# Attention steps split per engine and re-ordered into one table interleaved with the expert steps

A Trainium2 kernel in raw Bass, reviewed for correctness before it was run.

## The reference

~~~python
import numpy as np
import jax
import jax.numpy as jnp
def _softmax(x, axis=-1):
    return jax.nn.softmax(x, axis=axis)
def _gelu(x):
    return jax.nn.gelu(x, approximate=True)
def _silu(x):
    return jax.nn.silu(x)
def _sigmoid(x):
    return jax.nn.sigmoid(x)
def _layernorm(x, axis=-1, eps=1e-05):
    m = jnp.mean(x, axis=axis, keepdims=True)
    v = jnp.var(x, axis=axis, keepdims=True)
    return (x - m) / jnp.sqrt(v + eps)
def _scatter_add(tgt, idx, src, axis=0):
    return tgt.at[idx].add(src)
def _segment_sum(src, seg, n):
    return jax.ops.segment_sum(src, seg, n)
kernel_name = 'mk_adaln_d1_jaxref_r8_bed3bb'
def setup_inputs(seed: int=0):
    np.random.seed(seed)
    _w = jnp.asarray
    def _L0_attn_setup():
        import math
        import jax, jax.numpy as jnp
        import numpy as np
        B, S, D, H = (2, 256, 128, 16)
        HD = D // H
        key = jax.random.key(seed)
        k1, k2, k3 = jax.random.split(key, 3)
        h = jax.random.normal(k1, (B, S, D), dtype=jnp.float32)
        Wqvk = jax.random.normal(k2, (D, 3 * D), dtype=jnp.float32) * (1.0 / math.sqrt(D))
        Wo = jax.random.normal(k3, (D, D), dtype=jnp.float32) * (1.0 / math.sqrt(D))
        return {'h': h, 'Wqvk': Wqvk, 'Wo': Wo}
    _L0_attn_in = _L0_attn_setup()
    def _L0_ffn_setup():
        import jax, jax.numpy as jnp
        import numpy as np
        B, S, D = (2, 256, 128)
        E, H, K = (8, 704, 2)
        N_RESERVED = 4
        key = jax.random.key(seed)
        ks = jax.random.split(key, 5)
        scale = 0.02
        x = jax.random.normal(ks[0], (B, S, D), dtype=jnp.float32)
        gate_w = jax.random.normal(ks[1], (E, D), dtype=jnp.float32) * scale
        w1 = jax.random.normal(ks[2], (E, D, H), dtype=jnp.float32) * scale
        w3 = jax.random.normal(ks[3], (E, D, H), dtype=jnp.float32) * scale
        w2 = jax.random.normal(ks[4], (E, H, D), dtype=jnp.float32) * scale
        return {'x': x, 'gate_w': gate_w, 'w1': w1, 'w2': w2, 'w3': w3}
    _L0_ffn_in = _L0_ffn_setup()
    _L0_c = _w((lambda *s: np.random.randn(*s).astype(np.float32) * 0.05)(8, 128))
    _L0_wmod = _w((lambda *s: np.random.randn(*s).astype(np.float32) * 0.05)(128, 6 * 128) * 128 ** (-0.5))
    _d = {'L0_attn_h': _L0_attn_in['h'], 'L0_attn_Wqvk': _L0_attn_in['Wqvk'], 'L0_attn_Wo': _L0_attn_in['Wo'], 'L0_ffn_gate_w': _L0_ffn_in['gate_w'], 'L0_ffn_w1': _L0_ffn_in['w1'], 'L0_ffn_w2': _L0_ffn_in['w2'], 'L0_ffn_w3': _L0_ffn_in['w3'], 'L0_c': _L0_c, 'L0_wmod': _L0_wmod}
    _x0 = _d['L0_attn_h']
    _d['L0_attn_h'] = jax.random.normal(jax.random.fold_in(jax.random.key(seed), 1), (8, 256, 128), dtype=_x0.dtype)
    del _x0
    return _d
def reference(L0_attn_h, L0_attn_Wqvk, L0_attn_Wo, L0_ffn_gate_w, L0_ffn_w1, L0_ffn_w2, L0_ffn_w3, L0_c, L0_wmod):
    def _L0_attn_ref(h, Wqvk, Wo):
        import math
        import jax, jax.numpy as jnp
        import numpy as np
        B, S, D, H = (2, 256, 128, 16)
        HD = D // H
        b, s, d = h.shape
        qvk = (h @ Wqvk).reshape(b, s, 3, H, HD)
        q, v, k = (qvk[:, :, 0], qvk[:, :, 1], qvk[:, :, 2])
        scores = jnp.einsum('bshi,bthi->bsth', q, k)
        mask = jnp.where(jnp.arange(s)[None, :] > jnp.arange(s)[:, None], jnp.float32(-jnp.inf), jnp.float32(0.0))
        scores = scores + mask[None, :, :, None]
        scores = scores / math.sqrt(d)
        weights = jax.nn.softmax(scores, axis=2)
        wv = jnp.einsum('bsth,bthi->bshi', weights, v).reshape(b, s, d)
        return wv @ Wo
    def _L0_ffn_ref(x, gate_w, w1, w2, w3):
        import jax, jax.numpy as jnp
        import numpy as np
        B, S, D = (2, 256, 128)
        E, H, K = (8, 704, 2)
        N_RESERVED = 4
        b, s, d = x.shape
        T = b * s
        xf = x.reshape(T, d)
        logits = xf @ gate_w.T
        expert_ids = jnp.arange(E)
        logits = jnp.where(expert_ids[None, :] >= E - N_RESERVED, -jnp.inf, logits)
        weights = jax.nn.softmax(logits, axis=-1)
        top_w, top_idx = jax.lax.top_k(weights, K)
        top_w = top_w / jnp.sum(top_w, axis=-1, keepdims=True)
        cw = jnp.zeros((T, E), dtype=x.dtype).at[jnp.arange(T)[:, None], top_idx].add(top_w)
        h = jax.nn.silu(jnp.einsum('td,edh->teh', xf, w1)) * jnp.einsum('td,edh->teh', xf, w3)
        y = jnp.einsum('teh,ehd->ted', h, w2)
        out = jnp.einsum('te,ted->td', cw, y)
        return out.reshape(b, s, d)
    x = L0_attn_h
    mod = (_silu(L0_c) @ L0_wmod).reshape(L0_c.shape[0], 6, 1, -1)
    sa, ca, ga, sb, cb, gb = (mod[:, 0], mod[:, 1], mod[:, 2], mod[:, 3], mod[:, 4], mod[:, 5])
    ga = (2 * (ga >= 0) - 1) * jnp.maximum(jnp.abs(ga), 0.25)
    gb = (2 * (gb >= 0) - 1) * jnp.maximum(jnp.abs(gb), 0.25)
    h = _layernorm(x, axis=-1) * (1 + ca) + sa
    x = x + ga * _L0_attn_ref(h, L0_attn_Wqvk, L0_attn_Wo)
    h = _layernorm(x, axis=-1) * (1 + cb) + sb
    x = x + gb * _L0_ffn_ref(h, L0_ffn_gate_w, L0_ffn_w1, L0_ffn_w2, L0_ffn_w3)
    return x
_drawn_inputs = setup_inputs
def setup_inputs(seed=0):
    import zlib
    import numpy as np
    out = dict(_drawn_inputs(seed))
    spreads = {}
    factors = {'L0_ffn_gate_w': 8.0, 'L0_ffn_w1': 8.0, 'L0_ffn_w2': 8.0, 'L0_ffn_w3': 8.0}
    for name, (base, spread) in spreads.items():
        noise = np.random.default_rng([zlib.crc32(name.encode()), seed]).standard_normal(out[name].shape)
        drawn = base * np.exp(spread * noise) if base else spread * noise
        out[name] = jnp.asarray(drawn.astype(out[name].dtype))
    for name, factor in factors.items():
        out[name] = (out[name] * factor).astype(out[name].dtype)
    return out
~~~

## The kernel before

This version passed the check below.

Parts that the change does not touch are left out, as marked.

~~~python
import concourse.bass as bass
from concourse import mybir
from contextlib import ExitStack
def adaln_block_kernel(
    nc: bass.Bass,
    h: bass.AP,
    wqvk: bass.AP,
    wo: bass.AP,
    gate_w: bass.AP,
    w1: bass.AP,
    w2: bass.AP,
    w3: bass.AP,
    c: bass.AP,
    wmod: bass.AP,
    out: bass.AP,
):
    fp32, fp32r, bf16 = mybir.dt.float32, mybir.dt.float32r, mybir.dt.bfloat16
    ALU, ACT, AX = mybir.AluOpType, mybir.ActivationFunctionType, mybir.AxisListType
    NBATCH, SEQ, D = h.shape
    NMOD = wmod.shape[1] // D
    NEXP, _, HID = w1.shape
    OPEN = NEXP - 4
    HEADS = 16
    HD = D // HEADS
    SCORE_SCALE = float(D) ** -0.5
    LN_EPS = 1e-5
    GATE_FLOOR = 0.25
    MASKED = -1.0e30
    P = 128
    TILES = SEQ // P
    STRIP = 32
    GROUP = P // STRIP
    GROUPS = HEADS // GROUP
    REP = 3
    BANK = 512
    PAIRS = OPEN // 2
    FULL = HID // P
    HALF = HID - FULL * P
    assert 2 * HALF == P and SEQ == 2 * P
    UP = 2 * FULL + 1
    UNITS = PAIRS * UP
    LAG = 2
    SLOTS = 4
# ... lines 44 to 46 left out
    with ctx:
        def sb(name, shape, dt=fp32):
            return ctx.enter_context(nc.sbuf_tensor(name, shape, dt))
        def sem(name):
            return ctx.enter_context(nc.semaphore(name))
# ... lines 52 to 132 left out
        A = [ctx.enter_context(nc.psum_tensor(f"A{i}", [P, 2 * BANK], fp32)) for i in range(2)]
        T = ctx.enter_context(nc.psum_tensor("T", [P, BANK], fp32))
        G = ctx.enter_context(nc.psum_tensor("G", [P, BANK], fp32))
        U = ctx.enter_context(nc.psum_tensor("U", [P, BANK], fp32))
        Y = ctx.enter_context(nc.psum_tensor("Y", [P, BANK], fp32))
# ... lines 138 to 186 left out
        SETUP = 1
        N_A, N_T = 3 + 4 * GROUPS, 8 + GROUPS
        A_Q, A_K, A_S, A_E, A_O = 0, 1, 2, 2 + 2 * GROUPS, 2 + 4 * GROUPS
        (T_XN, T_V, T_MAX), T_PV = range(3), 3
        T_ATTN, T_WO, T_H2, T_LOGIT, T_SHARE = range(3 + GROUPS, 8 + GROUPS)
        G_USES = ([("share", 0), ("share", 1), ("share", OPEN)] + [("block", u) for u in range(FULL + 1)]
                  + [("share", 2)] + [("block", u) for u in range(FULL + 1, FULL + 4)] + [("share", OPEN + 1)]
                  + [("block", u) for u in range(FULL + 4, UP + 1)] + [("share", 3)]
                  + [("block", u) for u in range(UP + 1, UNITS)] + [("output", 0)])
        N_G = len(G_USES)
        LEAD = 20
        AFTER = [2, 3, 2, 1, 1, 1, 1, 1, 1, 1, 1, 2, 1, 1, 1, 1, 1, 1, 1, 1, 1, 1, 1, 1]
        assert PAIRS == 2 and FULL + 4 <= UP
        def attention_steps(cuts=()):
            S, E, W = "scores", "exps", "weigh"
            lots = [[("norm1",)], [("xnT",)], [("proj",)], [("v",), (S, 0, 0)]]
            lots += [[(S, n // 2, n % 2)] for n in range(1, 2 * GROUPS)]
            lots += [[("peaks",)], [(E, 0)], [(E, 1), (W, 0)], [(E, 2), (W, 1)], [(E, 3), (W, 2)], [(W, 3)],
                     [("back",)], [("attnT",)], [("wo",)], [("norm2",)], [("h2T",)], [("logits",)],
                     [("share",)]]
            return lots
        ATTENTION, EXPERTS = "attention", "experts"
        A_LOTS = attention_steps()
        EARLY = G_USES[:LEAD]
        LATE = G_USES[LEAD:]
        def merged():
            uses = [(EXPERTS, 1, use) for use in LATE] + [(EXPERTS, 0, use) for use in EARLY]
            order = []
            for lot, behind in zip(A_LOTS, AFTER):
                order += [(ATTENTION, -1, step) for step in lot]
                order += uses[:behind]
                del uses[:behind]
            assert not uses, uses
            return order
        MERGED = merged()
        FIRST = [(ATTENTION, step) for lot in A_LOTS for step in lot]
        for weight, behind in (("w2", ("back",)), ("w3", ("scores", 2, 0)), ("w1", ("proj",))):
            FIRST.insert(FIRST.index((ATTENTION, behind)) + 1, ("cut", weight))
        def run(eng, attention, experts, cut_weight=None):
            for part, step in FIRST:
                if part == ATTENTION:
                    attention(0, *step)
                elif cut_weight:
                    cut_weight(step)
            for part, back, step in MERGED:
                if part == ATTENTION:
                    attention(1, *step)
                elif back == 0:
                    experts(0, *step)
            with eng.Fori(1, NBATCH - 1) as b:
                for part, back, step in MERGED:
                    if part == ATTENTION:
                        attention(b + 1, *step)
                    else:
                        experts(b - back if back else b, *step)
            for b, uses in ((NBATCH - 2, LATE), (NBATCH - 1, G_USES)):
                for use in uses:
                    experts(b, *use)
        block = ctx.enter_context(nc.Block())
        def two_heads(n):
            return A[n % 2][:].rearrange("p (h i t) -> p h i t", h=2, i=TILES)
        def wait_apart(eng, s, value):
            eng.wait_ge(s, value)
            eng.sem_inc(waits_apart, 1)
        def unit_rows(w, raw, eng, s):
            n = 0
            for pair in range(PAIRS):
                e, u = 2 * pair, pair * UP
                flat = raw[:, u:u + UP, :].rearrange("p u f -> p (u f)")
                eng.dma_start(flat[:, 0:HID], w[e, :, :]).then_inc(s, 16)
                eng.dma_start(flat[:, HID:HID + HALF], w[e + 1, :, FULL * P:HID]).then_inc(s, 16)
                eng.dma_start(flat[:, HID + HALF:2 * HID], w[e + 1, :, 0:FULL * P]).then_inc(s, 16)
                n += 48
            return n
        W_IN = 48 * PAIRS
        @block.sync
        def _(sp):
            sp.dma_start(x_sb[:, 0:TILES, :],
                         h[0, :, :].rearrange("(t p) d -> p t d", p=P)).then_inc(x0_in, 16)
            sp.dma_start(wqvk_sb[:], wqvk).then_inc(attn_w_in, 16)
            sp.dma_start(wo_sb[:], wo).then_inc(attn_w_in, 16)
            sp.dma_start(x_sb[:, TILES:, :], h[1:, :, :].rearrange("b (t p) d -> p (b t) d", p=P)
                         ).then_inc(x_in, 16)
# ... lines 270 to 288 left out
        CUTS = {"w1": (w1_in, W_IN, w1_hi, w1_lo, 1), "w3": (w3_in, W_IN, w3_hi, w3_lo, 2),
                "w2": (w2_in, 64 * PAIRS, w2_hi, w2_lo, 3)}
        @block.gpsimd
        def _(pool):
# ... lines 293 to 320 left out
            def attention(b, part, *at):
# ... lines 322 to 326 left out
                elif part == "xnT":
                    pool.wait_ge(hi_ready, b + 1)
                    left(hT_lo[:], hT[:], hT_hi[:]).then_inc(lo_ready, 1)
                elif part == "exps":
                    g, = at
                    wait_apart(pool, a_read, SETUP + b * N_A + A_E + 2 * g + 2)
                    for pr in (probs0, probs1):
                        band = pr[:, g % 2, :, 0:P]
# ... lines 335 to 337 left out
                elif part == "h2T":
                    pool.wait_ge(h2_hi_ready, b + 1)
                    left(h2_lo[:, bass.ds(b * SEQ, SEQ)], h2[:],
                         h2_hi[:, bass.ds(b * SEQ, SEQ)]).then_inc(h2_cut, 1)
            def experts(b, part, n):
                if part == "share" and n < OPEN:
                    pool.wait_ge(xw_hi_ready, b * OPEN + n + 1)
                    left(xw_lo[:, n % 2, :], xw, xw_hi[:, n % 2, :]).then_inc(xw_cut, 1)
                elif part == "output" or part == "block" and n:
                    n = n - 1 if part == "block" else UNITS - 1
                    slot = n % SLOTS
                    pool.wait_ge(hid_hi_ready, b * UNITS + n + 1)
                    left(hid_lo[:, slot, :], hid[:, slot, :], hid_hi[:, slot, :]).then_inc(hid_cut, 1)
            def cut_weight(name):
                _, _, hi, lo, n = CUTS[name]
                pool.wait_ge(w_cut_hi, n)
                left(lo[:], w_raw, hi[:]).then_inc(w_cut, 1)
            run(pool, attention, experts, cut_weight)
        @block.scalar
        def _(act):
            act.dma_start(c_sb[:], c).then_inc(mod_in, 16)
            act.dma_start(gate_sb[:], gate_w[0:OPEN, :]).then_inc(mod_in, 16)
            act.dma_start(wmod_sb, wmod).then_inc(mod_in, 16)
            act.wait_ge(mod_in, 48)
            nc.scalar.activation(c_exp, c_sb[:], ACT.Exp, scale=-1.0).then_inc(setup_act, 1)
            act.wait_ge(wqk_step, 4)
            nc.scalar.activation(wqk_hi[:], wqk_f, ACT.Copy).then_inc(wqk_hi_ready, 1)
            def attention(b, part, *at):
                if part == "xnT":
                    act.wait_ge(t_read, SETUP + b * N_T + T_XN + 1)
                    nc.scalar.activation(hT_hi[:], hT[:], ACT.Copy).then_inc(hi_ready, 1)
                elif part == "proj":
                    act.wait_ge(a_written, b * N_A + A_Q + 1)
                    nc.scalar.activation(cut[:, 0, :, :], A[0][:].rearrange("p (g s) -> p g s", g=GROUPS),
                                         ACT.Copy).then_inc(cut_ready, 1)
                    act.wait_ge(a_written, b * N_A + A_K + 1)
                    for g in range(GROUPS):
                        last = nc.scalar.activation(cut[:, 1, g, :], A[1][:, g * SEQ:(g + 1) * SEQ],
                                                    ACT.Identity, bias=minus_row[:, g:g + 1])
                    last.then_inc(cut_ready, 1)
                elif part == "v":
                    act.wait_ge(t_written, b * N_T + T_V + 1)
                    nc.scalar.activation(v_ones[:, :, :, 0:HD].rearrange("p t h d -> p (t h) d"),
                                         T[:, 0:SEQ].rearrange("p (n d) -> p n d", d=HD),
                                         ACT.Copy).then_inc(t_read, 1)
                elif part == "exps":
                    g, = at
                    for hp in range(2):
                        n = A_E + 2 * g + hp
                        act.wait_ge(a_written, b * N_A + n + 1)
                        if g >= 2 and hp == 0:
                            act.wait_ge(t_written, b * N_T + T_PV + g - 1)
                        s, heads = two_heads(n), slice(2 * hp, 2 * hp + 2)
                        nc.scalar.activation(probs0[:, g % 2, heads, :], s[:, :, 0, :], ACT.Exp,
                                             scale=SCORE_SCALE)
                        nc.scalar.activation(probs1[:, g % 2, heads, :], s[:, :, 1, P:SEQ], ACT.Exp,
                                             scale=SCORE_SCALE).then_inc(a_read, 1)
                elif part == "weigh":
                    g, = at
                    act.wait_ge(t_written, b * N_T + T_PV + g + 1)
                    nc.scalar.activation(oT[:, g, :], T[:, 0:SEQ], ACT.Copy).then_inc(t_read, 1)
                elif part == "attnT":
                    act.wait_ge(t_written, b * N_T + T_ATTN + 1)
                    nc.scalar.activation(attnT[:], T[:, 0:SEQ], ACT.Copy).then_inc(t_read, 1)
                elif part == "h2T":
                    act.wait_ge(t_read, SETUP + b * N_T + T_H2 + 1)
                    nc.scalar.activation(h2_hi[:, bass.ds(b * SEQ, SEQ)], h2[:],
                                         ACT.Copy).then_inc(h2_hi_ready, 1)
                    nc.scalar.activation(h2T[:, bass.ds(b * SEQ, SEQ)], h2[:], ACT.Copy).then_inc(h2_kept, 1)
                elif part == "logits":
                    act.wait_ge(t_read, SETUP + b * N_T + T_LOGIT + 1)
                    nc.scalar.activation(prob[:], lshift[:], ACT.Exp).then_inc(prob_ready, 1)
            def experts(b, part, n):
                use = b * N_G + G_USES.index((part, n)) + 1
                if part == "share" and n < OPEN:
                    act.wait_ge(g_read, SETUP + use)
                    if n >= 2:
                        act.wait_ge(u_written, SETUP + b * UNITS + (FULL if n == 2 else UP))
                    nc.scalar.activation(xw_hi[:, n % 2, :], xw, ACT.Copy).then_inc(xw_hi_ready, 1)
                elif part == "share":
                    act.wait_ge(g_written, use)
                    nc.scalar.activation(pair_share, G[:, 0:SEQ], ACT.Copy).then_inc(g_read, 1)
                elif part == "block":
                    act.wait_ge(g_written, use)
                    nc.scalar.activation(th[:, n % 2, :], G[:, 0:SEQ], ACT.Tanh, scale=0.5).then_inc(tanh_done, 1)
                    round_hidden(b, n - 1)
                elif part == "output":
                    round_hidden(b, UNITS - 1)
            def round_hidden(b, n):
                if n < 0:
                    return
                act.wait_ge(u_read, SETUP + b * UNITS + n + 1)
                if n % UP == FULL:
                    act.wait_ge(scaled, b * PAIRS + n // UP + 1)
                if n >= SLOTS:
                    act.wait_ge(down_done, b * UNITS + n - SLOTS + 1)
                nc.scalar.activation(hid_hi[:, n % SLOTS, :], hid[:, n % SLOTS, :],
                                     ACT.Copy).then_inc(hid_hi_ready, 1)
            def cut_weight(name):
                s, full, hi, _, _ = CUTS[name]
                act.wait_ge(s, full)
                nc.scalar.activation(hi[:], w_raw, ACT.Copy).then_inc(w_cut_hi, 1)
            run(act, attention, experts, cut_weight)
        @block.tensor
        def _(pe):
            def cut_product(dst, w_hi, w_lo, x_hi, x_lo, start=True, stop=True):
                nc.tensor.matmul(dst, w_hi, x_hi, start=start, stop=False)
                nc.tensor.matmul(dst, w_hi, x_lo, start=False, stop=False)
                return nc.tensor.matmul(dst, w_lo, x_hi, start=False, stop=stop)
            pe.wait_ge(consts, 4)
            pe.wait_ge(mod_in, 48)
            nc.tensor.transpose(T[:, 0:OPEN], gate_sb[:], ident[0:OPEN, 0:OPEN]).then_inc(setup_pe, 1)
            pe.wait_ge(setup_dve, 3)
            nc.tensor.transpose(G[:, 0:NBATCH], c_silu, ident[0:NBATCH, 0:NBATCH]).then_inc(setup_pe, 1)
            pe.wait_ge(setup_dve, 4)
            for m in range(NMOD):
                last = nc.tensor.matmul(U[:, m * NBATCH:(m + 1) * NBATCH], wmod_sb[:, m * D:(m + 1) * D],
                                        cT[:], start=True, stop=True)
            last.then_inc(u_written, 1)
            for b in range(NBATCH):
                last = nc.tensor.matmul(A[0][:, b * D:(b + 1) * D], c_rows[:, b, :], wmod_sb[:, 2 * D:3 * D],
                                        start=True, stop=True)
            last.then_inc(setup_pe, 1)
            pe.wait_ge(attn_w_in, 32)
            def attention(b, part, *at):
                def t_free(n):
                    pe.wait_ge(t_read, SETUP + b * N_T + n)
                def a_free(n):
                    pe.wait_ge(a_read, SETUP + b * N_A + max(n - 1, 0))
                def transposed(src, t):
                    for i in range(TILES):
                        last = nc.tensor.transpose(T[:, i * P:(i + 1) * P], src(i), ident[:])
                    last.then_inc(t_written, 1)
                if part == "xnT":
                    pe.wait_ge(xn_ready, b * 2 + 1)
                    t_free(T_XN)
                    transposed(lambda i: xn[:, 0, i, :], T_XN)
                elif part == "proj":
                    pe.wait_ge(lo_ready, b + 1)
                    pe.wait_ge(wqk_ready, 1)
                    for n in (A_Q, A_K):
                        a_free(n)
                        for g in range(GROUPS):
                            cols = slice(g * P, (g + 1) * P)
                            last = cut_product(A[n][:, g * SEQ:(g + 1) * SEQ], wqk_hi[:, n, cols],
                                               wqk_lo[:, n, cols], hT_hi[:], hT_lo[:])
                        last.then_inc(a_written, 1)
                elif part == "v":
                    t_free(T_V)
                    for i in range(TILES):
                        last = nc.tensor.matmul(T[:, i * P:(i + 1) * P], hT[:, i * P:(i + 1) * P],
                                                wqvk_sb[:, D:2 * D], start=True, stop=True)
                    last.then_inc(t_written, 1)
                elif part == "scores":
                    g, hp = at
                    n = A_S + 2 * g + hp
                    a_free(n)
                    if n == A_S:
                        pe.wait_ge(a_read, SETUP + b * N_A + 2)
                    dst = two_heads(n)
                    for k in range(2):
# ... lines 499 to 501 left out
                    for i in range(TILES):
                        for k in range(2):
                            rows = slice((2 * hp + k) * STRIP, (2 * hp + k + 1) * STRIP)
                            last = nc.tensor.matmul(dst[:, k, i, :], q_rows[rows, g, i * P:(i + 1) * P],
                                                    k_rows[rows, g, :], start=False, stop=True,
                                                    skip_group_check=True)
                    last.then_inc(a_written, 1)
                elif part == "peaks":
                    pe.wait_ge(a_read, SETUP + b * N_A + A_E)
                    t_free(T_MAX)
                    transposed(lambda i: peak[:, i, :, :].rearrange("p j r -> p (j r)"), T_MAX)
# ... lines 513 to 527 left out
                elif part == "weigh":
# ... lines 529 to 534 left out
                    for j in range(GROUP):
                        last = nc.tensor.matmul(T[j * STRIP:(j + 1) * STRIP, P:SEQ],
                                                v_ones[:, 1, g * GROUP + j, :], probs1[:, g % 2, j, :],
                                                start=False, stop=True)
                    last.then_inc(t_written, 1)
                elif part == "back":
                    a_free(A_O)
                    t_free(T_ATTN)
                    for i in range(TILES):
                        for g in range(GROUPS):
                            last = nc.tensor.transpose(A[0][:, i * BANK + g * P:i * BANK + (g + 1) * P],
                                                       oT[:, g, i * P:(i + 1) * P], ident[:])
                    last.then_inc(a_written, 1)
                elif part == "attnT":
                    pe.wait_ge(a_read, SETUP + b * N_A + N_A)
                    transposed(lambda i: attn[:, i, :, :].rearrange("p h d -> p (h d)"), T_ATTN)
                elif part == "wo":
                    t_free(T_WO)
                    for i in range(TILES):
                        last = nc.tensor.matmul(T[:, i * D:(i + 1) * D], attnT[:, i * P:(i + 1) * P],
                                                wo_gated[:, bass.ds(b, 1), :].rearrange("p a d -> p (a d)"),
                                                start=True, stop=True)
                    last.then_inc(t_written, 1)
                elif part == "h2T":
                    pe.wait_ge(xn_ready, b * 2 + 2)
                    transposed(lambda i: xn[:, 1, i, :], T_H2)
                elif part == "logits":
                    t_free(T_LOGIT)
                    for i in range(TILES):
                        last = nc.tensor.matmul(T[:, i * OPEN:(i + 1) * OPEN], h2[:, i * P:(i + 1) * P],
                                                gate_wT[:], start=True, stop=True)
                    last.then_inc(t_written, 1)
                elif part == "share":
                    pe.wait_ge(share_ready, b + 1)
                    for i in range(TILES):
                        last = nc.tensor.transpose(T[0:2 * OPEN, i * P:(i + 1) * P],
                                                   share_cut[:, i, :].bitcast(fp32), ident[:])
                    last.then_inc(t_written, 1)
            def down(b, u):
                pe.wait_ge(hid_cut, b * UNITS + u + 1)
                cut_product(Y[:, 0:SEQ], w2_hi[:, u, :], w2_lo[:, u, :], hid_hi[:, u % SLOTS, :],
                            hid_lo[:, u % SLOTS, :], start=u == 0, stop=u == UNITS - 1).then_inc(down_done, 1)
            def experts(b, part, n):
                tokens = bass.ds(b * SEQ, SEQ)
                use = b * N_G + G_USES.index((part, n))
                if part == "share":
                    if n == 0:
                        pe.wait_ge(t_read, SETUP + b * N_T + N_T)
                    wait_apart(pe, g_read, SETUP + use)
                    nc.tensor.matmul(G[:, 0:SEQ], sel[:, n, :], shareT[:, tokens], start=True,
                                     stop=True).then_inc(g_written, 1)
                elif part == "block":
                    if n == 0:
                        pe.wait_ge(h2_cut, b + 1)
                        pe.wait_ge(w_cut, 3)
                    pe.wait_ge(g_read, SETUP + use)
                    cut_product(G[:, 0:SEQ], w1_hi[:, n, :], w1_lo[:, n, :], h2_hi[:, tokens],
                                h2_lo[:, tokens]).then_inc(g_written, 1)
                    s = expert_of(n % UP)
                    if n % UP in (0, FULL + 1):
                        pe.wait_ge(xw_cut, b * OPEN + 2 * (n // UP) + s + 1)
                    pe.wait_ge(u_read, SETUP + b * UNITS + n)
                    xs = (h2_hi[:, tokens], h2_lo[:, tokens]) if s is None else \
                        (xw_hi[:, s, :], xw_lo[:, s, :])
                    cut_product(U[:, 0:SEQ], w3_hi[:, n, :], w3_lo[:, n, :], *xs).then_inc(u_written, 1)
                    if n >= LAG:
                        down(b, n - LAG)
                else:
                    for u in range(UNITS - LAG, UNITS):
                        down(b, u)
                    pe.wait_ge(g_read, SETUP + use)
                    pe.wait_ge(y_read, b + 1)
                    for i in range(TILES):
                        last = nc.tensor.transpose(G[:, i * P:(i + 1) * P], yT[:, i * P:(i + 1) * P], ident[:])
                    last.then_inc(g_written, 1)
            run(pe, attention, experts)
        @block.vector
        def _(dve):
            done = [0]
            def setup(ins):
                done[0] += 1
                ins.then_inc(setup_dve, 1)
# ... lines 617 to 654 left out
            for n, at in ((0, 0), (1, 2 * D)):
                dst = wqk_f[:, n, :].rearrange("p (h r) -> p h r", r=STRIP)
                for r in range(REP):
                    last = nc.vector.tensor_copy(dst[:, :, r * HD:(r + 1) * HD],
                                                 wqvk_sb[:, at:at + D].rearrange("p (h d) -> p h d", d=HD))
            last.then_inc(wqk_step, 1)
            nc.vector.memset(v_ones[:, :, :, HD:HD + 1], 1.0)
            id_rows = ident[:].rearrange("p (j r) -> p j r", r=STRIP)
# ... lines 663 to 673 left out
            STEPS = 15
            step = [0]
            def attention(b, part, *at):
                if part == "norm1":
                    step[0] = 0
                def then(ins):
                    step[0] += 1
                    ins.then_inc(dve_step, 1)
                    wait_apart(dve, dve_step, b * STEPS + step[0])
                def t_wait(n):
                    dve.wait_ge(t_written, b * N_T + n + 1)
                def norm(src, k):
                    for i in range(TILES):
                        ins = nc.vector.bn_stats(stats[:, k, i, :], src[:, bass.ds(b * TILES + i, 1), :]
                                                 .rearrange("p a d -> p (a d)"))
                    then(ins)
                    for i in range(TILES):
                        ins = nc.vector.bn_aggr(mv[:, k, i, :], stats[:, k, i, :])
                    then(ins)
                    nc.vector.tensor_scalar_add(veps[:, k, :], mv[:, k, :, 1], LN_EPS).then_inc(var_ready, 1)
                    dve.wait_ge(rstd_ready, b * 2 + k + 1)
                    for i in range(TILES):
                        ins = nc.vector.tensor_scalar(
                            xn[:, k, i, :], src[:, bass.ds(b * TILES + i, 1), :].rearrange("p a d -> p (a d)"),
                            mv[:, k, i, 0:1], rstd[:, k, i:i + 1], ALU.subtract, ALU.mult)
                    ins.then_inc(xn_ready, 1)
                if part == "norm1":
                    norm(x_sb, 0)
                elif part == "xnT":
                    t_wait(T_XN)
                    nc.vector.tensor_scalar(hT[:], T[:, 0:SEQ], mod[:, 1, bass.ds(b, 1)],
                                            mod[:, 0, bass.ds(b, 1)], ALU.mult, ALU.add).then_inc(t_read, 1)
                elif part == "proj":
                    for n, rows, low in ((A_Q, q_rows, low_q), (A_K, k_rows, low_k)):
                        dve.wait_ge(cut_ready, b * 2 + n + 1)
                        nc.vector.scalar_tensor_tensor(
                            out=rows[:].rearrange("p g s -> p (g s)"),
                            in0=cut[:, n, :, :].rearrange("p g s -> p (g s)").bitcast(fp32),
                            scalar=low[:, 0:1], in1=A[n][:], op0=ALU.mult, op1=ALU.add).then_inc(a_read, 1)
                elif part == "scores":
                    g, hp = at
                    n = A_S + 2 * g + hp
                    dve.wait_ge(a_written, b * N_A + n + 1)
                    for i in range(TILES):
                        ins = nc.vector.reduce_max(peak[:, i, 2 * hp:2 * hp + 2, REP * HD + g],
                                                   two_heads(n)[:, :, i, 0:(i + 1) * P], AX.X)
                    ins.then_inc(a_read, 1)
                elif part == "peaks":
                    t_wait(T_MAX)
                    nc.vector.tensor_tensor(q_max[:], q_rows[:].bitcast(fp32),
                                            T[:, 0:SEQ].unsqueeze(1).to_broadcast([P, GROUPS, SEQ]),
                                            ALU.add).then_inc(t_read, 1)
                elif part == "back":
                    dve.wait_ge(a_written, b * N_A + A_O + 1)
                    sums = A[0][:].rearrange("p (t h r) -> p t h r", t=TILES, r=STRIP)
                    then(nc.vector.reciprocal(rden[:], sums[:, :, :, HD]))
                    nc.vector.tensor_tensor(attn[:], sums[:, :, :, 0:HD],
                                            rden[:].unsqueeze(3).to_broadcast([P, TILES, HEADS, HD]),
                                            ALU.mult).then_inc(a_read, 1)
                elif part == "wo":
                    t_wait(T_WO)
                    tiles = bass.ds(b * TILES, TILES)
                    nc.vector.tensor_tensor(x1[:, tiles, :], x_sb[:, tiles, :],
                                            T[:, 0:SEQ].rearrange("p (t d) -> p t d", t=TILES),
                                            ALU.add).then_inc(t_read, 1)
                elif part == "norm2":
                    wait_apart(dve, t_read, SETUP + b * N_T + T_WO + 1)
                    norm(x1, 1)
                elif part == "h2T":
                    t_wait(T_H2)
                    nc.vector.tensor_scalar(h2[:], T[:, 0:SEQ], mod[:, 4, bass.ds(b, 1)],
                                            mod[:, 3, bass.ds(b, 1)], ALU.mult, ALU.add).then_inc(t_read, 1)
                elif part == "logits":
                    t_wait(T_LOGIT)
                    logits = T[:, 0:TILES * OPEN].rearrange("p (t e) -> p t e", e=OPEN)
                    then(nc.vector.reduce_max(lmax[:], logits, AX.X))
                    nc.vector.tensor_tensor(lshift[:], logits,
                                            lmax[:].unsqueeze(2).to_broadcast([P, TILES, OPEN]),
                                            ALU.subtract).then_inc(t_read, 1)
                elif part == "share":
                    dve.wait_ge(prob_ready, b + 1)
                    square = [P, TILES, OPEN, OPEN]
                    other = prob[:].unsqueeze(2).to_broadcast(square)
                    own = prob[:].unsqueeze(3).to_broadcast(square)
                    nc.vector.tensor_tensor(above[:], other, own, ALU.is_gt)
                    then(nc.vector.tensor_tensor(same[:], other, own, ALU.is_equal))
                    then(nc.vector.tensor_tensor(same[:], same[:], before[:].unsqueeze(1).to_broadcast(square),
                                                 ALU.mult))
                    then(nc.vector.tensor_tensor(above[:], above[:], same[:], ALU.add))
                    then(nc.vector.reduce_sum(rank[:], above[:], AX.X))
                    then(nc.vector.scalar_tensor_tensor(out=kept[:], in0=rank[:], scalar=2.0, in1=prob[:],
                                                        op0=ALU.is_lt, op1=ALU.mult))
                    then(nc.vector.reduce_sum(ksum[:], kept[:], AX.X))
                    then(nc.vector.reciprocal(krec[:], ksum[:]))
                    then(nc.vector.scalar_tensor_tensor(out=share[:], in0=kept[:], scalar=0.5,
                                                        in1=krec[:].unsqueeze(2).to_broadcast([P, TILES, OPEN]),
                                                        op0=ALU.mult, op1=ALU.mult))
                    then(nc.vector.tensor_copy(share_cut[:, :, 0:OPEN], share[:]))
                    nc.vector.tensor_tensor(share_cut[:, :, OPEN:], share[:],
                                            share_cut[:, :, 0:OPEN].bitcast(fp32),
                                            ALU.subtract).then_inc(share_ready, 1)
                    t_wait(T_SHARE)
                    nc.vector.tensor_copy(shareT[:, bass.ds(b * SEQ, SEQ)],
                                          T[0:2 * OPEN, 0:SEQ]).then_inc(t_read, 1)
                    assert step[0] == STEPS, step[0]
            def experts(b, part, n):
                tokens = bass.ds(b * SEQ, SEQ)
                use = b * N_G + G_USES.index((part, n)) + 1
                if part == "share" and n < OPEN:
# ... lines 783 to 785 left out
                    else:
                        dve.wait_ge(h2_kept, b + 1)
                    nc.vector.tensor_tensor(xw, h2T[:, tokens], G[:, 0:SEQ], ALU.mult).then_inc(g_read, 1)
                elif part == "block":
                    dve.wait_ge(tanh_done, b * UNITS + n + 1)
# ... lines 791 to 797 left out
                    nc.vector.tensor_tensor(hid[:, n % SLOTS, :], glu[:, n % 2, :], U[:, 0:SEQ],
                                            ALU.mult).then_inc(u_read, 1)
                    if n % UP == FULL:
                        dve.wait_ge(u_read, SETUP + b * UNITS + n + 1)
                        dve.wait_ge(g_read, SETUP + b * N_G + G_USES.index(("share", OPEN + n // UP)) + 1)
                        nc.vector.tensor_tensor(hid[:, n % SLOTS, :], hid[:, n % SLOTS, :], pair_share,
                                                ALU.mult).then_inc(scaled, 1)
                elif part == "output":
                    dve.wait_ge(down_done, b * UNITS + UNITS)
                    nc.vector.tensor_scalar(yT, Y[:, 0:SEQ], mod[:, 5, bass.ds(b, 1)], None,
                                            ALU.mult).then_inc(y_read, 1)
                    dve.wait_ge(g_written, use)
                    dve.wait_ge(out_free, b + 1)
                    nc.vector.tensor_tensor(y_out, x1[:, bass.ds(b * TILES, TILES), :],
                                            G[:, 0:SEQ].rearrange("p (t d) -> p t d", t=TILES),
                                            ALU.add).then_inc(g_read, 1)
            dve.wait_ge(x0_in, 16)
            dve.wait_ge(x_in, 16)
            run(dve, attention, experts)
_INS = ['L0_attn_h', 'L0_attn_Wqvk', 'L0_attn_Wo', 'L0_ffn_gate_w', 'L0_ffn_w1', 'L0_ffn_w2', 'L0_ffn_w3',
        'L0_c', 'L0_wmod']
def kernel(**inputs):
    import numpy as _np
    import concourse.bacc as _bacc
    from concourse import mybir as _mybir
# ... lines 823 to 825 left out
    for name in _INS:
        a = _np.ascontiguousarray(inputs[name])
        arrays[f"in_{name}_dram"] = a
        args.append(nc.dram_tensor(f"in_{name}_dram", a.shape, _mybir.dt.from_np(a.dtype), kind="ExternalInput").ap())
    shape = inputs['L0_attn_h'].shape
    args.append(nc.dram_tensor("out_0_dram", shape, _mybir.dt.float32, kind="ExternalOutput").ap())
# ... lines 832 to 835 left out
~~~

## The change

The change replaces the coarse attention steps, which every engine visited, with an `ORDER` table whose entries name the engines that run each piece. Projection is split into its query and key halves, the norms into moments and scaling, and the routing weights into rank, share and spread. Each piece can then sit where its inputs are expected to be ready, with expert matmuls of the neighbouring batches filling the gaps. Arithmetic, buffers and semaphore numbering stay as they were.

~~~diff
--- before.py
+++ after.py
@@ -193,53 +193,84 @@
                   + [("share", 2)] + [("block", u) for u in range(FULL + 1, FULL + 4)] + [("share", OPEN + 1)]
                   + [("block", u) for u in range(FULL + 4, UP + 1)] + [("share", 3)]
                   + [("block", u) for u in range(UP + 1, UNITS)] + [("output", 0)])
         N_G = len(G_USES)
+        assert PAIRS == 2 and FULL + 4 <= UP
+        ORDER = [
+            ([("VG", "norm1")], 1),
+            ([("V", "scale1")], 1),
+            ([("T", "xnT")], 1),
+            ([("VS", "xnT")], 1),
+            ([("G", "xnT"), ("T", "v")], 1),
+            ([("T", "proj", A_Q), ("T", "proj", A_K), ("S", "v")], 1),
+            ([("S", "proj", A_Q)], 1),
+            ([("V", "proj", A_Q), ("S", "proj", A_K)], 1),
+            ([("V", "proj", A_K)], 1),
+            ([("T", "scores", 0, 0), ("T", "scores", 0, 1)], 0),
+            ([("V", "scores", 0, 0), ("T", "scores", 1, 0)], 1),
+            ([("V", "scores", 0, 1), ("T", "scores", 1, 1)], 0),
+            ([("V", "scores", 1, 0), ("T", "scores", 2, 0)], 1),
+            ([("V", "scores", 1, 1), ("T", "scores", 2, 1)], 0),
+            ([("V", "scores", 2, 0), ("T", "scores", 3, 0)], 1),
+            ([("V", "scores", 2, 1), ("T", "scores", 3, 1)], 0),
+            ([("V", "scores", 3, 0)], 1),
+            ([("V", "scores", 3, 1), ("T", "peaks")], 1),
+            ([("V", "peaks")], 1),
+            ([("T", "exps", 0)], 0),
+            ([("SG", "exps", 0), ("T", "exps", 1)], 1),
+            ([("SG", "exps", 1), ("T", "exps", 2), ("T", "weigh", 0)], 1),
+            ([("S", "weigh", 0), ("SG", "exps", 2), ("T", "exps", 3), ("T", "weigh", 1)], 1),
+            ([("S", "weigh", 1), ("SG", "exps", 3), ("T", "weigh", 2)], 1),
+            ([("S", "weigh", 2), ("T", "weigh", 3)], 1),
+            ([("S", "weigh", 3), ("T", "back")], 1),
+            ([("V", "back")], 1),
+            ([("T", "attnT")], 0),
+            ([("S", "attnT")], 1),
+            ([("T", "wo")], 1),
+            ([("V", "wo"), ("VG", "norm2")], 1),
+            ([("V", "scale2")], 1),
+            ([("T", "h2T")], 0),
+            ([("VSG", "h2T")], 1),
+            ([("T", "logits")], 0),
+            ([("VS", "logits")], 1),
+            ([("V", "rank")], 1),
+            ([("V", "share")], 1),
+            ([("T", "spread")], 0),
+            ([("V", "spread")], 0),
+        ]
         LEAD = 20
-        AFTER = [2, 3, 2, 1, 1, 1, 1, 1, 1, 1, 1, 2, 1, 1, 1, 1, 1, 1, 1, 1, 1, 1, 1, 1]
-        assert PAIRS == 2 and FULL + 4 <= UP
-        def attention_steps(cuts=()):
-            S, E, W = "scores", "exps", "weigh"
-            lots = [[("norm1",)], [("xnT",)], [("proj",)], [("v",), (S, 0, 0)]]
-            lots += [[(S, n // 2, n % 2)] for n in range(1, 2 * GROUPS)]
-            lots += [[("peaks",)], [(E, 0)], [(E, 1), (W, 0)], [(E, 2), (W, 1)], [(E, 3), (W, 2)], [(W, 3)],
-                     [("back",)], [("attnT",)], [("wo",)], [("norm2",)], [("h2T",)], [("logits",)],
-                     [("share",)]]
-            return lots
         ATTENTION, EXPERTS = "attention", "experts"
-        A_LOTS = attention_steps()
         EARLY = G_USES[:LEAD]
         LATE = G_USES[LEAD:]
         def merged():
             uses = [(EXPERTS, 1, use) for use in LATE] + [(EXPERTS, 0, use) for use in EARLY]
             order = []
-            for lot, behind in zip(A_LOTS, AFTER):
-                order += [(ATTENTION, -1, step) for step in lot]
+            for steps, behind in ORDER:
+                order += [(ATTENTION, -1, step) for step in steps]
                 order += uses[:behind]
                 del uses[:behind]
-            assert not uses, uses
-            return order
+            return order + uses
         MERGED = merged()
-        FIRST = [(ATTENTION, step) for lot in A_LOTS for step in lot]
-        for weight, behind in (("w2", ("back",)), ("w3", ("scores", 2, 0)), ("w1", ("proj",))):
-            FIRST.insert(FIRST.index((ATTENTION, behind)) + 1, ("cut", weight))
-        def run(eng, attention, experts, cut_weight=None):
-            for part, step in FIRST:
-                if part == ATTENTION:
+        FIRST = [step for steps, _ in ORDER for step in steps]
+        for weight, behind in (("w2", ("T", "back")), ("w3", ("T", "scores", 2, 0)), ("w1", ("T", "proj", A_K))):
+            FIRST.insert(FIRST.index(behind) + 1, ("SG", "cut", weight))
+        def run(eng, letter, attention, experts, cut_weight=None):
+            for engines, *step in FIRST:
+                if letter in engines and step[0] == "cut":
+                    cut_weight(step[1])
+                elif letter in engines:
                     attention(0, *step)
-                elif cut_weight:
-                    cut_weight(step)
             for part, back, step in MERGED:
-                if part == ATTENTION:
-                    attention(1, *step)
-                elif back == 0:
+                if part == EXPERTS and back == 0:
                     experts(0, *step)
+                elif part == ATTENTION and letter in step[0]:
+                    attention(1, *step[1:])
             with eng.Fori(1, NBATCH - 1) as b:
                 for part, back, step in MERGED:
-                    if part == ATTENTION:
-                        attention(b + 1, *step)
-                    else:
+                    if part == EXPERTS:
                         experts(b - back if back else b, *step)
+                    elif letter in step[0]:
+                        attention(b + 1, *step[1:])
             for b, uses in ((NBATCH - 2, LATE), (NBATCH - 1, G_USES)):
                 for use in uses:
                     experts(b, *use)
         block = ctx.enter_context(nc.Block())
@@ -351,9 +382,9 @@
             def cut_weight(name):
                 _, _, hi, lo, n = CUTS[name]
                 pool.wait_ge(w_cut_hi, n)
                 left(lo[:], w_raw, hi[:]).then_inc(w_cut, 1)
-            run(pool, attention, experts, cut_weight)
+            run(pool, "G", attention, experts, cut_weight)
         @block.scalar
         def _(act):
             act.dma_start(c_sb[:], c).then_inc(mod_in, 16)
             act.dma_start(gate_sb[:], gate_w[0:OPEN, :]).then_inc(mod_in, 16)
@@ -366,16 +397,18 @@
                 if part == "xnT":
                     act.wait_ge(t_read, SETUP + b * N_T + T_XN + 1)
                     nc.scalar.activation(hT_hi[:], hT[:], ACT.Copy).then_inc(hi_ready, 1)
                 elif part == "proj":
-                    act.wait_ge(a_written, b * N_A + A_Q + 1)
-                    nc.scalar.activation(cut[:, 0, :, :], A[0][:].rearrange("p (g s) -> p g s", g=GROUPS),
-                                         ACT.Copy).then_inc(cut_ready, 1)
-                    act.wait_ge(a_written, b * N_A + A_K + 1)
-                    for g in range(GROUPS):
-                        last = nc.scalar.activation(cut[:, 1, g, :], A[1][:, g * SEQ:(g + 1) * SEQ],
-                                                    ACT.Identity, bias=minus_row[:, g:g + 1])
-                    last.then_inc(cut_ready, 1)
+                    n, = at
+                    act.wait_ge(a_written, b * N_A + n + 1)
+                    if n == A_Q:
+                        nc.scalar.activation(cut[:, n, :, :], A[n][:].rearrange("p (g s) -> p g s", g=GROUPS),
+                                             ACT.Copy).then_inc(cut_ready, 1)
+                    else:
+                        for g in range(GROUPS):
+                            last = nc.scalar.activation(cut[:, n, g, :], A[n][:, g * SEQ:(g + 1) * SEQ],
+                                                        ACT.Identity, bias=minus_row[:, g:g + 1])
+                        last.then_inc(cut_ready, 1)
                 elif part == "v":
                     act.wait_ge(t_written, b * N_T + T_V + 1)
                     nc.scalar.activation(v_ones[:, :, :, 0:HD].rearrange("p t h d -> p (t h) d"),
                                          T[:, 0:SEQ].rearrange("p (n d) -> p n d", d=HD),
@@ -436,9 +469,9 @@
             def cut_weight(name):
                 s, full, hi, _, _ = CUTS[name]
                 act.wait_ge(s, full)
                 nc.scalar.activation(hi[:], w_raw, ACT.Copy).then_inc(w_cut_hi, 1)
-            run(act, attention, experts, cut_weight)
+            run(act, "S", attention, experts, cut_weight)
         @block.tensor
         def _(pe):
             def cut_product(dst, w_hi, w_lo, x_hi, x_lo, start=True, stop=True):
                 nc.tensor.matmul(dst, w_hi, x_hi, start=start, stop=False)
@@ -474,15 +507,15 @@
                     transposed(lambda i: xn[:, 0, i, :], T_XN)
                 elif part == "proj":
                     pe.wait_ge(lo_ready, b + 1)
                     pe.wait_ge(wqk_ready, 1)
-                    for n in (A_Q, A_K):
-                        a_free(n)
-                        for g in range(GROUPS):
-                            cols = slice(g * P, (g + 1) * P)
-                            last = cut_product(A[n][:, g * SEQ:(g + 1) * SEQ], wqk_hi[:, n, cols],
-                                               wqk_lo[:, n, cols], hT_hi[:], hT_lo[:])
-                        last.then_inc(a_written, 1)
+                    n, = at
+                    a_free(n)
+                    for g in range(GROUPS):
+                        cols = slice(g * P, (g + 1) * P)
+                        last = cut_product(A[n][:, g * SEQ:(g + 1) * SEQ], wqk_hi[:, n, cols],
+                                           wqk_lo[:, n, cols], hT_hi[:], hT_lo[:])
+                    last.then_inc(a_written, 1)
                 elif part == "v":
                     t_free(T_V)
                     for i in range(TILES):
                         last = nc.tensor.matmul(T[:, i * P:(i + 1) * P], hT[:, i * P:(i + 1) * P],
@@ -563,9 +596,9 @@
                     for i in range(TILES):
                         last = nc.tensor.matmul(T[:, i * OPEN:(i + 1) * OPEN], h2[:, i * P:(i + 1) * P],
                                                 gate_wT[:], start=True, stop=True)
                     last.then_inc(t_written, 1)
-                elif part == "share":
+                elif part == "spread":
                     pe.wait_ge(share_ready, b + 1)
                     for i in range(TILES):
                         last = nc.tensor.transpose(T[0:2 * OPEN, i * P:(i + 1) * P],
                                                    share_cut[:, i, :].bitcast(fp32), ident[:])
@@ -606,9 +639,9 @@
                     pe.wait_ge(y_read, b + 1)
                     for i in range(TILES):
                         last = nc.tensor.transpose(G[:, i * P:(i + 1) * P], yT[:, i * P:(i + 1) * P], ident[:])
                     last.then_inc(g_written, 1)
-            run(pe, attention, experts)
+            run(pe, "T", attention, experts)
         @block.vector
         def _(dve):
             done = [0]
             def setup(ins):
@@ -681,36 +714,40 @@
                     ins.then_inc(dve_step, 1)
                     wait_apart(dve, dve_step, b * STEPS + step[0])
                 def t_wait(n):
                     dve.wait_ge(t_written, b * N_T + n + 1)
-                def norm(src, k):
+                def moments(src, k):
                     for i in range(TILES):
                         ins = nc.vector.bn_stats(stats[:, k, i, :], src[:, bass.ds(b * TILES + i, 1), :]
                                                  .rearrange("p a d -> p (a d)"))
                     then(ins)
                     for i in range(TILES):
                         ins = nc.vector.bn_aggr(mv[:, k, i, :], stats[:, k, i, :])
                     then(ins)
                     nc.vector.tensor_scalar_add(veps[:, k, :], mv[:, k, :, 1], LN_EPS).then_inc(var_ready, 1)
+                def scale(src, k):
                     dve.wait_ge(rstd_ready, b * 2 + k + 1)
                     for i in range(TILES):
                         ins = nc.vector.tensor_scalar(
                             xn[:, k, i, :], src[:, bass.ds(b * TILES + i, 1), :].rearrange("p a d -> p (a d)"),
                             mv[:, k, i, 0:1], rstd[:, k, i:i + 1], ALU.subtract, ALU.mult)
                     ins.then_inc(xn_ready, 1)
                 if part == "norm1":
-                    norm(x_sb, 0)
+                    moments(x_sb, 0)
+                elif part == "scale1":
+                    scale(x_sb, 0)
                 elif part == "xnT":
                     t_wait(T_XN)
                     nc.vector.tensor_scalar(hT[:], T[:, 0:SEQ], mod[:, 1, bass.ds(b, 1)],
                                             mod[:, 0, bass.ds(b, 1)], ALU.mult, ALU.add).then_inc(t_read, 1)
                 elif part == "proj":
-                    for n, rows, low in ((A_Q, q_rows, low_q), (A_K, k_rows, low_k)):
-                        dve.wait_ge(cut_ready, b * 2 + n + 1)
-                        nc.vector.scalar_tensor_tensor(
-                            out=rows[:].rearrange("p g s -> p (g s)"),
-                            in0=cut[:, n, :, :].rearrange("p g s -> p (g s)").bitcast(fp32),
-                            scalar=low[:, 0:1], in1=A[n][:], op0=ALU.mult, op1=ALU.add).then_inc(a_read, 1)
+                    n, = at
+                    rows, low = ((q_rows, low_q), (k_rows, low_k))[n]
+                    dve.wait_ge(cut_ready, b * 2 + n + 1)
+                    nc.vector.scalar_tensor_tensor(
+                        out=rows[:].rearrange("p g s -> p (g s)"),
+                        in0=cut[:, n, :, :].rearrange("p g s -> p (g s)").bitcast(fp32),
+                        scalar=low[:, 0:1], in1=A[n][:], op0=ALU.mult, op1=ALU.add).then_inc(a_read, 1)
                 elif part == "scores":
                     g, hp = at
                     n = A_S + 2 * g + hp
                     dve.wait_ge(a_written, b * N_A + n + 1)
@@ -737,9 +774,11 @@
                                             T[:, 0:SEQ].rearrange("p (t d) -> p t d", t=TILES),
                                             ALU.add).then_inc(t_read, 1)
                 elif part == "norm2":
                     wait_apart(dve, t_read, SETUP + b * N_T + T_WO + 1)
-                    norm(x1, 1)
+                    moments(x1, 1)
+                elif part == "scale2":
+                    scale(x1, 1)
                 elif part == "h2T":
                     t_wait(T_H2)
                     nc.vector.tensor_scalar(h2[:], T[:, 0:SEQ], mod[:, 4, bass.ds(b, 1)],
                                             mod[:, 3, bass.ds(b, 1)], ALU.mult, ALU.add).then_inc(t_read, 1)
@@ -749,9 +788,9 @@
                     then(nc.vector.reduce_max(lmax[:], logits, AX.X))
                     nc.vector.tensor_tensor(lshift[:], logits,
                                             lmax[:].unsqueeze(2).to_broadcast([P, TILES, OPEN]),
                                             ALU.subtract).then_inc(t_read, 1)
-                elif part == "share":
+                elif part == "rank":
                     dve.wait_ge(prob_ready, b + 1)
                     square = [P, TILES, OPEN, OPEN]
                     other = prob[:].unsqueeze(2).to_broadcast(square)
                     own = prob[:].unsqueeze(3).to_broadcast(square)
@@ -760,8 +799,9 @@
                     then(nc.vector.tensor_tensor(same[:], same[:], before[:].unsqueeze(1).to_broadcast(square),
                                                  ALU.mult))
                     then(nc.vector.tensor_tensor(above[:], above[:], same[:], ALU.add))
                     then(nc.vector.reduce_sum(rank[:], above[:], AX.X))
+                elif part == "share":
                     then(nc.vector.scalar_tensor_tensor(out=kept[:], in0=rank[:], scalar=2.0, in1=prob[:],
                                                         op0=ALU.is_lt, op1=ALU.mult))
                     then(nc.vector.reduce_sum(ksum[:], kept[:], AX.X))
                     then(nc.vector.reciprocal(krec[:], ksum[:]))
@@ -771,8 +811,9 @@
                     then(nc.vector.tensor_copy(share_cut[:, :, 0:OPEN], share[:]))
                     nc.vector.tensor_tensor(share_cut[:, :, OPEN:], share[:],
                                             share_cut[:, :, 0:OPEN].bitcast(fp32),
                                             ALU.subtract).then_inc(share_ready, 1)
+                elif part == "spread":
                     t_wait(T_SHARE)
                     nc.vector.tensor_copy(shareT[:, bass.ds(b * SEQ, SEQ)],
                                           T[0:2 * OPEN, 0:SEQ]).then_inc(t_read, 1)
                     assert step[0] == STEPS, step[0]
@@ -812,9 +853,9 @@
                                             G[:, 0:SEQ].rearrange("p (t d) -> p t d", t=TILES),
                                             ALU.add).then_inc(g_read, 1)
             dve.wait_ge(x0_in, 16)
             dve.wait_ge(x_in, 16)
-            run(dve, attention, experts)
+            run(dve, "V", attention, experts)
 _INS = ['L0_attn_h', 'L0_attn_Wqvk', 'L0_attn_Wo', 'L0_ffn_gate_w', 'L0_ffn_w1', 'L0_ffn_w2', 'L0_ffn_w3',
         'L0_c', 'L0_wmod']
 def kernel(**inputs):
     import numpy as _np
~~~

## The check

The check is the build for the chip, then a run in the instruction-level simulator with its race detector on. The run must end, and the outputs must be finite and agree with the reference within bounds. The ways it can end:

A. it passes
B. a data race: two accesses to the same memory (SBUF, PSUM or DRAM) that nothing orders, a PSUM bank conflict among them
C. a semaphore race: a wait that different increments can meet, or an increment or clear that is not ordered with a wait and can change what the wait sees
D. deadlock or hang: instructions wait on each other for ever, whether the build finds the cycle, the simulator stops, or the run times out
E. NaN or inf turns up in an output or on the way
F. wrong values: finite, but they differ from the reference by more than the check allows
G. a read of memory that was never written or still holds another tile's data, or an access out of bounds
H. the build refuses the kernel: no space, an operand or instruction that the hardware rules do not allow, or a check of the builder such as low-precision accumulation
I. the chip stops the program with an error

## The review, before the run

**Coverage of letters.** Steps are now filtered by letter, so a missing letter would drop work.
- Tensor: xnT, v, proj ×2, scores, peaks, exps, weigh, back, attnT, wo, h2T, logits, spread are all listed with T.
- Scalar: xnT, v, proj ×2, exps, weigh, attnT, h2T, logits are all listed with S.
- Vector: all fifteen kinds of step appear, including scale1, scale2, rank, share and spread.
- Pool: xnT, exps and h2T are visible. The norms must be in the omitted lines, since nothing shown raises `rstd_ready`; "VG" covers both.

**Deadlock.** Every engine runs a subsequence of one list, so it suffices that each piece waits only on earlier pieces.
- `("T","v")` waits on `t_free(T_V)`, i.e. V's xnT one lot earlier.
- `("T","proj",A_Q)` waits on `lo_ready` from G xnT, in the lot before.
- T scores 0,0 needs `a_read` +2, which both V proj pieces have given. T scores 3,0 is use 8 and needs 7: two proj plus scores 0,0 to 2,0, which is 7.
- T exps 2 is uses 14 and 15 and needs 13 and 14, met by S exps 1 listed just before it. T exps 3 needs 15 and 16, met by S exps 2.
- T weigh g needs `t_read` 3+g, met by V peaks for g=0 and S weigh g−1 after that.
- T back needs `a_read` 17 and `t_read` 7, both met.

Expert steps keep their mutual order. Their attention inputs (`h2_kept`, `h2_cut`, the full `t_read`) belong to a batch finished one pass earlier. The `behind` counts sum to 30 against 29 uses, so the list empties exactly. Output, the ninth use, falls after V proj A_K.

**Tensor runs exps 2 before weigh 0.** This order is new. The A tensors are guarded by `a_read`. The reuse of `probs0[:, 0]` is guarded on ScalarE by `t_written >= b*N_T + T_PV + g - 1`. For g=2 that is 4, i.e. weigh 0 done. ScalarE's own order is still E0 E1 W0 E2 W1 E3 W2 W3.

**v ahead of proj.** The matmul reads `hT`, ordered directly by `t_read`, so losing the detour through `lo_ready` is harmless. Writing `v_ones` follows `t_written`, which TensorE raises in order after the previous batch's weigh. If Pool clears `v_ones` in setup, the order still holds through Pool norm1, `rstd_ready`, V scale1, PE xnT, PE v. T is not reused until peaks, which waits `t_free(T_MAX)`.

**proj split.** `cut_ready` counts 2b+1 and 2b+2, and V waits `b * 2 + n + 1`. ScalarE may read A[1] while VectorE reads A[0], which are separate bank pairs. PE refills neither before `a_read` allows it.

**Weight cuts.** Pool's sequence is unchanged. ScalarE now cuts w1 before v and proj instead of after proj. It waits `w1_in` 96 (2 pairs × 48), raised by the sync queue. Visible users of setup data that could share the raw buffer finish before attention starts. The cut order w1, w3, w2 still matches 1, 2, 3 in `CUTS`.

**Vector's own hazards.** The `then` calls are 2 + 1 + 2 + 1 + 4 + 5 = 15 = `STEPS`. The split after `reduce_sum(rank[:]…)` leaves its wait in place. Scale still waits `rstd_ready`. PE h2T has no `t_free`, but `xn_ready` comes after V has waited for its own read of T in norm2.

**Semaphore order.** `t_read` increments stay serial because PE writes T use n only after use n−1 is read. `a_read` keeps its sequence: V 1–10, S 11–18, V 19.

**Shapes, build, numerics.** `step[1:]` and `*step` unpack to the right arguments, and `FIRST.index` finds all three anchors. No operand or formula changes, so values, initialisation and bounds are as before.

**Least trust:** the ScalarE w1 cut moved ahead of v and proj, because the sync engine's waits before that load are not shown. Next is exps 2 ahead of weigh 0, whose Tensor waits are partly omitted.

Chances: A 83%, B 5%, C 2%, D 5%, E 1%, F 1%, G 1%, H 2%, I 0%.

Forecast: A

## The result

The version passed the check.

## Why

The run passed the build, the simulator and the race detector. The reasons below come from the visible code. Every altered order named as a slip is not run.

**One list for all engines.** `run` walks `FIRST` and `MERGED` on the four compute engines. Each keeps the attention entries whose letters include its own (`letter in engines`, `letter in step[0]`) and takes every expert use. Each of the four therefore runs a subsequence of one order; the sync queue has its own stream, partly in omitted lines. No cycle can form among the four while waits point at earlier entries, or go one way inside a shared entry. In `("VS", "xnT")` ScalarE waits on VectorE's `t_read`, and VectorE waits on nothing from ScalarE there.

**Exps 2 ahead of weigh 0 on TensorE.** This is the riskiest new order.
- TensorE exps 2 writes uses 14 and 15. Its code is in omitted lines; if it calls `a_free` as scores does, it asks for 13 and 14 reads. Ten come from VectorE and four from ScalarE exps 0 and 1, which do not need weigh 0.
- ScalarE exps 2 overwrites `probs0[:, 0]`. It first runs `act.wait_ge(t_written, b * N_T + T_PV + g - 1)`, which is 4 for g=2, so weigh 0 has been written.
- Moving TensorE exps 3 ahead of weigh 0 as well would break it. TensorE would stop at exps 3 wanting `a_read` 15, with weigh 0 later in its stream. ScalarE gives 15 in exps 2, but would be stopped before that, in its own weigh 0 step, waiting for TensorE's weigh 0. That is a deadlock.

**v ahead of proj.**
- The v matmul reads `hT` after `t_free(T_V)`, which VectorE raises with the instruction that writes `hT`.
- T is used in the same order as before (xnT, v, peaks), so the positional counts still fit.
- With v moved behind peaks, TensorE would sit at `t_free(T_MAX)` for a second read that only ScalarE's v step gives, after a matmul still ahead of it.

**Projection in halves.** The waits `b * 2 + n + 1` on `cut_ready` still match one increment per half, query first. VectorE's two `a_read` increments are the two that scores 0,0 waits for with `SETUP + b * N_A + 2`.

**Norm and routing splits.** In `MERGED`, expert work now sits on VectorE between moments and scale, and between rank and share.
- `scale` still opens with `dve.wait_ge(rstd_ready, b * 2 + k + 1)`.
- `rank` ends in `then(nc.vector.reduce_sum(rank[:], above[:], AX.X))`, whose wait precedes the read in `share`. Ending it without `then` would leave a read after write on one engine with no wait.
- The `then` calls still total 15, which `assert step[0] == STEPS` checks at build.

**Expert uses.** There are 29 uses (22 blocks, 6 shares, 1 output) and the counts in `ORDER` sum to 30, so the list empties. A smaller sum would drop no use either, because `return order + uses` appends the rest. LATE's nine uses come before EARLY, as before. Each use reads attention results of a batch finished in an earlier pass.

**Weight cuts.** ScalarE meets the w1 cut before v and proj, and the order w1, w3, w2 still matches 1, 2, 3 in `CUTS`. The conditions under which the sync queue loads `w_raw` are in omitted lines. The pass shows they are met, but the visible code does not show how.

The evidence does not settle whether the new order is faster, nor which lines of the omitted TensorE exps and weigh code carry the rest of the ordering.

## On a chip

A simulator pass leaves real engine timing open. By the Trainium skill's page "PSUM — Partial Sum Buffer", two engines on one bank and quadrant at once raise an error with no stall, so the new overlaps on A and T rest on the semaphores, some of whose waits are in omitted lines. No chip run is shown.

## The review in hindsight

The forecast of A was right. The deciding step was to treat each compute engine's stream as a subsequence of one list and then check waits with numbers. The best example is TensorE exps 2, which needs reads 13 and 14, while `probs0` stays guarded by a `t_written` count of 4. The per-letter coverage list closed the simple way a table rewrite can lose work. The count of 30 against 29 shows that the list empties, though a shortfall would have been appended by `return order + uses`.

There is one small flaw. "It suffices that each piece waits only on earlier pieces" is too narrow. Shared entries such as `("VSG", "h2T")` hold waits between engines inside one entry, and the expert output step has TensorE and VectorE waiting on each other in turn. These are sound because each engine's own order inside the step fits the chain, and the expert code is unchanged. The review did not say so.

The place it trusted least, the earlier w1 cut on ScalarE, rested on omitted lines and proved harmless.

## What to carry to other kernels

When coarse steps are split per engine, check at least three things: every engine's pieces are still listed, each positional semaphore keeps its order of increments, and every wait points back in the common order or, inside a shared step, at work that its engine can reach first. Queues outside the common list need their own check. Where one engine runs ahead, find the buffer whose guard lies on another engine and count how far ahead it may go before the two wait on each other. A split inside one engine's chain needs a completion wait or an explicit drain between the write in one half and the read in the other, since the Trainium skill's page "VectorE: DVE Perf Modes" says program order alone does not make a same-engine read after write safe.
